# A change to a kernel

A Trainium2 kernel in Tile. Each change is traced through the code before it is run; then its result is given, and at the end why.

## The inputs

From the reference program:

~~~python
kernel_name = 'mk_conv_preact_d4_conv_nhwc192_1dd14b'
~~~

The reference program's inputs, by name, type and shape:

~~~text
x: float32 [8, 56, 56, 192]
L0_conv_p_w: float32 [576, 192]
L0_conv_p_b: float32 [576]
L0_conv_q_w: float32 [576, 192]
L0_conv_q_b: float32 [576]
L0_conv_v_w: float32 [576, 192]
L0_conv_v_b: float32 [576]
L0_conv_o_w: float32 [192, 576]
L0_conv_o_b: float32 [192]
L0_conv_slope: float32 [1, 576]
L0_conv_t1_w0: float32 [32, 1]
L0_conv_t1_b0: float32 [32]
L0_conv_t1_ws: float32 [3, 32, 32]
L0_conv_t1_bs: float32 [3, 32]
L0_conv_t1_wo: float32 [576, 32]
L0_conv_t1_bo: float32 [576]
L0_conv_t2_w0: float32 [32, 1]
L0_conv_t2_b0: float32 [32]
L0_conv_t2_ws: float32 [3, 32, 32]
L0_conv_t2_bs: float32 [3, 32]
L0_conv_t2_wo: float32 [576, 32]
L0_conv_t2_bo: float32 [576]
L1_conv_gamma: float32 [192]
L1_conv_beta: float32 [192]
L1_conv_w_qkv: float32 [192, 576]
L1_conv_b_qkv: float32 [576]
L1_conv_rel_table: float32 [169, 6]
L1_conv_w_proj: float32 [192, 192]
L1_conv_b_proj: float32 [192]
L1_conv_mask_matrix: float32 [64, 49, 49]
L2_conv_W_in: float32 [192, 384]
L2_conv_b_in: float32 [384]
L2_conv_conv_w: float32 [384, 1, 3, 3]
L2_conv_ln_g: float32 [384]
L2_conv_ln_b: float32 [384]
L2_conv_W_out: float32 [384, 192]
L2_conv_b_out: float32 [192]
L3_conv_dw_kernel: float32 [7, 7, 1, 192]
L3_conv_dw_bias: float32 [192]
L3_conv_ln_gamma: float32 [192]
L3_conv_ln_beta: float32 [192]
L3_conv_w0: float32 [192, 768]
L3_conv_b0: float32 [768]
L3_conv_w1: float32 [768, 192]
L3_conv_b1: float32 [192]
L3_conv_gamma: float32 [192]
~~~

## The kernel

This version passes the check below. Parts that the changes do not touch are left out, as marked.

~~~python
from contextlib import ExitStack
import numpy as np
import concourse.bass as bass
import concourse.tile as tile
from concourse import mybir
from concourse.masks import make_identity
from concourse._compat import with_exitstack
F32 = mybir.dt.float32
AF = mybir.ActivationFunctionType
ALU = mybir.AluOpType
AX = mybir.AxisListType
PSUM = bass.MemoryType.PSUM
DRAM = bass.MemoryType.DRAM
B, H, W, C = 8, 56, 56, 192
NT = H * W
HC = 96
TT = 392
NTT = NT // TT
D1 = 576
DCH = [(0, 128), (128, 128), (256, 128), (384, 128), (512, 64)]
NSUB = D1 // 64
PASSES = [((0, 1), (0, 1, 2, 3)), ((2, 3), (4, 5, 6, 7)), ((4,), (8,))]
DPERM = [128 * c + 32 * (s % 4) + i for cs, ss in PASSES[:2] for s in ss for c in cs for i in range(32)]
DPERM += range(512, D1)
HEADS, HD, WN = 6, 32, 49
IN_ORDER = {mybir.EngineType.PE, mybir.EngineType.Activation, mybir.EngineType.DVE}
C2 = 384
EXP = 768
NPAIR = H // 2
NB = NPAIR + 3
WS = 64
QR = 56 * 64
OP = 2 * WS
BAND = 4 * OP
BL = BAND + OP
CG = 16
# ... lines 37 to 40 left out
NH = NT // 2
NTH = NH // TT
PH = NPAIR // 2
_VECS = [
# ... lines 45 to 50 left out
VOFF = {}
NV = 0
# ... lines 53 to 55 left out
def _reversed(ap):
    dims = [list(d) for d in ap.ap]
    step, num = dims[-1]
    return bass.AP(ap.tensor, ap.offset + (num - 1) * step, dims[:-1] + [[-step, num]])
@with_exitstack
def kernel_body(ctx: ExitStack, tc: tile.TileContext, a: dict, out: bass.AP):
    nc = tc.nc
    nimg = a["x"].shape[0]
    const = ctx.enter_context(tc.tile_pool(name="const", bufs=1))
    dram = ctx.enter_context(tc.tile_pool(name="dram", bufs=1, space=DRAM))
    def load_halves(pool, src, name):
        t = pool.tile([128, 3, NH], F32, name=name)
        for s in range(2):
            nc.sync.dma_start(
                t[64 * s:64 * s + 64], src.rearrange("(j p) n -> p j n", p=64)[:, :, s * NH:(s + 1) * NH]
            )
        return t
    def resident(name, eng=nc.sync, pool=const):
        t = pool.tile(list(a[name].shape), F32, name=name + "_sb", bufs=1)
        eng.dma_start(t, a[name])
        return t
    vecs = resident("vecs")
    gmath = resident("gmath")
    def vec(name, i=0, rows=128):
        o = VOFF[name] + i
        return vecs[0:rows, o:o + 1]
    ident = const.tile([128, 128], F32, name="ident")
    make_identity(nc, ident)
    eps5 = const.tile([128, 1], F32, name="eps5")
    nc.gpsimd.memset(eps5, 1e-5)
    eps6 = const.tile([128, 1], F32, name="eps6")
    nc.gpsimd.memset(eps6, 1e-6)
    lsb = const.tile([128, 3], F32, name="lsb")
# ... lines 89 to 91 left out
    coef = [dram.tile([NSUB, 111, 64], F32, name=f"coef{i}") for i in range(2)]
    none = dram.tile([QR], F32, name="none")
    left, right = (dram.tile([(nimg * W + 64) * NSUB, QR], F32, name=n) for n in ("left", "right"))
    qv_row = lambda b, s: (b * NSUB + s) * W
    toep_row = lambda s: nimg * NSUB * W + 64 * s
    x1 = [dram.tile([C, NT], F32, name=f"x1_{b}") for b in range(nimg)]
    bmask = dram.tile([8, 128, 3 * 4 * 2 * WN], F32, name="bmask")
    zd = [dram.tile([OP, C, NB], F32, name=f"zd{b}") for b in range(nimg)]
    yd = [dram.tile([OP, C, NPAIR], F32, name=f"yd{b}") for b in range(nimg)]
    x2 = [dram.tile([C, NT], F32, name=f"x2_{b}") for b in range(nimg)]
    pd = [dram.tile([128, C2, P2], F32, name=f"pd{b}") for b in range(nimg)]
    md = [dram.tile([2 * W, C2, NPAIR], F32, name=f"md{b}") for b in range(nimg)]
    xd = [dram.tile([128, 3, NH], F32, name=f"xd{b}") for b in range(nimg)]
    def gn_piece(st, x, t):
        for j in range(3):
            nc.vector.bn_stats(st[:, j, t], x[:, j, bass.ts(t, TT)])
    def gn_aggregate(st, mv):
        for j in range(3):
            nc.vector.bn_aggr(mv[:, j, :], st[:, j].rearrange("p t s -> p (t s)"))
    def gn_finish(mv, sc, sh, pool, psum, ptag):
        n = mv.shape[1]
        def over_groups(v, name):
            if ptag == "mm":
                ps = psum.tile([128, 512], F32, name=name, tag="mm", bufs=3)
            elif ptag == "y":
                ps = psum.tile([128, TT], F32, name=name, tag="y")
            elif ptag == "gn":
                ps = psum.tile([128, 3], F32, name=name, tag="gn", bufs=1)
            else:
                ps = psum.tile([128, 2, 512], F32, name=name, tag=ptag)[:, 0]
# ... lines 122 to 129 left out
        mean = pool.tile([128, n, 3], F32, name="gh_mean")
        nc.vector.tensor_copy(mean, over_groups(mv[:, :, :, 0], "gh_m"))
        d = pool.tile([128, n, 3], F32, name="gh_d")
# ... lines 133 to 138 left out
        nc.vector.scalar_tensor_tensor(sh, mean, -1.0, sc, ALU.mult, ALU.mult)
    def run(steps):
        for _ in steps:
            pass
    def ln_pieces(st, yl, ns):
        for n in ns:
            nc.vector.bn_stats(st[:, n], yl[:, :, n])
    def ln_var(st, nch, pool):
        P, _, n, _ = st.shape
        new = lambda name: pool.tile([P, 2, PH], F32, name=name)[:, :, 0:n]
        mean, d, var = new("ln_mean"), new("ln_d"), new("ln_var")
        nc.vector.tensor_tensor(mean, st[:, :, :, 1], st[:, :, :, 4], ALU.add)
        nc.vector.tensor_tensor(d, st[:, :, :, 1], st[:, :, :, 4], ALU.subtract)
        nc.vector.tensor_tensor(d, d, d, ALU.mult)
        nc.vector.tensor_tensor(var, st[:, :, :, 2], st[:, :, :, 5], ALU.add)
        nc.vector.tensor_scalar(var, var, 1.0 / nch, None, ALU.mult)
        nc.vector.scalar_tensor_tensor(var, d, 0.25, var, ALU.mult, ALU.add)
        return mean, var
    def ln_rows(mean, var, eps, pool):
        P, _, n = var.shape
        new = lambda name: pool.tile([P, 2, PH], F32, name=name)[:, :, 0:n]
        rs, mr = new("ln_rs"), new("ln_mr")
        nc.scalar.activation(rs, var, AF.Sqrt, bias=eps[0:P])
        nc.vector.reciprocal(rs, rs)
        nc.vector.scalar_tensor_tensor(mr, mean, -0.5, rs, ALU.mult, ALU.mult)
        return rs, mr
    def in_halves(st):
        return st.rearrange("p (s n) k -> p s n k", s=2)
    def toeplitz_rows(psum, pool, rows):
        pos = pool.tile([32, 111], F32, name="pos", bufs=1)
        nc.scalar.dma_start(pos, a["pos"])
        wsT = pool.tile([32, 2, 3, 32], F32, name="wsT", bufs=1)
        nc.scalar.dma_start(wsT, a["wsT"])
        woT = pool.tile([32, 2, D1], F32, name="woT", bufs=1)
        nc.scalar.dma_start(woT, a["woT"])
        so = VOFF["slope"]
        pw = pool.tile([128, 5, 56], F32, name="pw", bufs=1)
# ... lines 176 to 187 left out
        dec = pool.tile([128, 5, 111], F32, name="dec", bufs=1)
# ... lines 189 to 191 left out
        for i in range(2):
            m = f"m{i + 1}_"
            h = pool.tile([32, 111], F32, name=f"h{i}")
# ... lines 195 to 197 left out
        for l in range(3):
            yield
            for i in range(2):
                ps = psum.tile([128, 2, 512], F32, name="hps", tag="qv")
                nc.tensor.matmul(ps[0:32, 0, 0:111], wsT[:, i, l, :], hs[i], start=True, stop=True)
                hs[i] = pool.tile([32, 111], F32, name=f"h{i}")
# ... lines 204 to 206 left out
        cts = [pool.tile([111, D1], F32, name=f"ct{i}", bufs=1) for i in range(2)]
        for c, (d0, M) in enumerate(DCH):
            yield
            cos = []
            for i in range(2):
                ps = psum.tile([128, 2, 512], F32, name="aps", tag="qv")
                nc.tensor.matmul(ps[0:M, 0, 0:111], woT[:, i, d0:d0 + M], hs[i], start=True, stop=True)
                co = pool.tile([128, 111], F32, name=f"co{i}")
# ... lines 215 to 219 left out
            for i in range(2):
                ps = psum.tile([128, 2, 512], F32, name="cps0", tag="qv")
# ... lines 222 to 225 left out
        zero = pool.tile([128, QR // 128], F32, name="zero", bufs=1)
# ... lines 227 to 229 left out
        def row(i, w0):
            nc.scalar.dma_start(
                parts[i][w0], coef[i][:, 55 - w0:111 - w0].rearrange("s l d -> s (l d)")
            )
        def zeros(i, k):
            nc.scalar.dma_start(parts[i][k], none.partition_broadcast(NSUB))
        rows += [lambda i=i, k=k: zeros(i, k) for i in range(2) for k in range(W, 64)]
        rows += [lambda i=i, w0=w0: row(i, w0) for i in range(2) for w0 in range(W)]
    def build_bias_mask(psum, pool, masks):
        rev = pool.tile([WN, WN], F32, name="rev", bufs=1)
        nc.gpsimd.dma_start(rev, a["rev49"])
        raw = pool.tile([WN, HEADS, WN], F32, name="raw", bufs=1)
# ... lines 242 to 249 left out
        bt = pool.tile([128, HEADS, WN], F32, name="bt", bufs=1)
        nc.vector.memset(bt, 0.0)
        bp = psum.tile([128, 2, 512], F32, name="bp", tag="qv")[0:WN, 0, 0:HEADS * WN]
# ... lines 253 to 256 left out
        def eighth(g):
            mk = pool.tile([128, 4, WN], F32, name="mk", bufs=1)
            nc.gpsimd.memset(mk, 0.0)
            for r in range(2):
                nc.gpsimd.dma_start(mk[64 * r:64 * r + WN], mask[g, r])
            bm = pool.tile([128, 3, 4, 2, WN], F32, name="bmt", bufs=1)
            for h in range(HEADS):
                nc.vector.tensor_tensor(
                    bm[:, h % 3, :, h // 3, :], mk, bt[:, h:h + 1, :].to_broadcast([128, 4, WN]), ALU.add
                )
            nc.gpsimd.dma_start(bmask[g], bm.rearrange("p a b c d -> p (a b c d)"))
        masks += [lambda g=g: eighth(g) for g in range(8)]
    def layer0_load(b, pool):
        x = pool.tile([128, 3, NH], F32, name="x0")
        nc.gpsimd.dma_start(x, a["x"][b])
        return x
    def layer0_in(b, x, pool, psum):
        sc, sh = scsh[:, b, 0], scsh[:, b, 1]
        st = pool.tile([128, 3, NTH, 6], F32, name="gh_st")
        for t in range(NTH):
            gn_piece(st, x, t)
        mv = pool.tile([128, 1, 3, 2], F32, name="gh_mv")
        gn_aggregate(st, mv[:, 0])
        run(gn_finish(mv, scsh[:, b:b + 1, 0], scsh[:, b:b + 1, 1], pool, psum, "qv"))
        xn = pool.tile([128, 3, NH], F32, name="xn0")
        for j in range(3):
            nc.vector.tensor_scalar(xn[:, j], x[:, j], sc[:, j:j + 1], sh[:, j:j + 1], ALU.mult, ALU.add)
        return xn
    def layer0_qv(b, xn, pool, psum, w_qv, b_qv, between):
# ... lines 286 to 288 left out
        for i in range(PH):
            qv = pool.tile([2 * W, 2, D1], F32, name="qv", bufs=3)
            for n in range(2):
                ns = slice(n * D1 // 2, (n + 1) * D1 // 2)
                ps = [psum.tile([2 * W, 2, 512], F32, name=f"qv{s}", tag="qv") for s in range(2)]
# ... lines 294 to 300 left out
                for s in range(2):
                    act = pool.tile([2 * W, 2, D1 // 2], F32, name="act", bufs=4)
# ... lines 303 to 305 left out
            for s in range(2):
# ... lines 307 to 311 left out
                for r in range(2):
# ... lines 313 to 315 left out
                    )
            for step in between[i]:
                step()
    def layer0_block(b, s, raws):
        raw = [raws.tile([128, QR], F32, name=n) for n in ("lt", "rt")]
        rows_qv, rows_t = qv_row(b, s), toep_row(s)
        for t, z, even, odd in ((raw[0], left, rows_t, rows_qv), (raw[1], right, rows_qv, rows_t)):
            one = z[even:even + 64]
            nc.sync.dma_start(
                t, bass.AP(one.tensor, one.offset, [[QR, 64], [(odd - even) * QR, 2], [1, QR]]),
            )
        return raw
    def layer0_operand(copy, raw, name, bufs, d0, nu, pool):
        c = pool.tile([128, 2, 8, W], F32, name=name, bufs=bufs)
        copy(c[:, 0:nu], raw.rearrange("p (w u d) -> p u d w", u=nu, d=64 // nu)[:, :, d0:d0 + 8])
        return c
    def layer0_products(op, nu, lc, rc):
        for i in range(8):
            for u in range(nu):
                nc.tensor.matmul(op[64 * u:64 * u + W, i, :], lc[:, u, i], rc[:, u, i], start=True, stop=True)
    def layer0_gate(g, chunks, o, x, xn, st, pool, psum, w_p, w_o):
        for t in range(NTH):
            ts = bass.ts(t, TT)
            gated = []
            for u, c in enumerate(chunks):
                d0, M = DCH[c]
                ps = psum.tile([128, 2, 512], F32, name="pj", bufs=1)
# ... lines 343 to 348 left out
                pp = pool.tile([128, 2, TT], F32, name=f"pp{u}", bufs=1)
                nc.scalar.activation(pp[0:M], ps[0:M, :, 0:TT], AF.Silu, bias=vec("p_b", c, M))
                ot = psum.tile([128, 2, 512], F32, name="ot", bufs=1)
# ... lines 352 to 361 left out
            for j in range(3):
                y = psum.tile([128, TT], F32, name="y")
# ... lines 364 to 377 left out
    def layer0_mix(pool, raws, psum, ops, w_p, w_o, loaded):
        def load(b):
            x = pool.tile([128, 3, NH], F32, name="x0")
            nc.sync.dma_start(x, a["x"][b])
            return x
        def normed(b, x):
            xn = pool.tile([128, 3, NH], F32, name="xn0", bufs=1)
            for j in range(3):
                nc.vector.tensor_scalar(
                    xn[:, j], x[:, j], scsh[:, b, 0, j:j + 1], scsh[:, b, 1, j:j + 1], ALU.mult, ALU.add
                )
            return xn
        def store(b, x):
            for s in range(2):
                nc.sync.dma_start(
                    x1[b].rearrange("(j p) n -> p j n", p=64)[:, :, s * NH:(s + 1) * NH], x[64 * s:64 * s + 64]
                )
        x, xn, gate, left_over, st = [load(0)], None, iter(()), 0, None
        todo = [
            (b, s, d0, len(chunks)) for b in range(nimg) for chunks, subs in PASSES for s in subs
# ... lines 398 to 401 left out
        def right_operand():
            i = len(rcs)
            if i < len(todo):
                b, s, d0, nu = todo[i]
                blocks.append(layer0_block(b, s, raws) if d0 == 0 else blocks[-1])
                rcs.append(layer0_operand(copies[i % 2], blocks[i][1], "rc", 3, d0, nu, pool))
        def left_operand():
            i = len(lcs)
            if i < len(todo):
                lcs.append(layer0_operand(nc.gpsimd.tensor_copy, blocks[i][0], "lc", 2, *todo[i][2:], pool))
# ... lines 412 to 415 left out
        for b in range(nimg):
            for g, (chunks, subs) in enumerate(PASSES):
                nu = len(chunks)
                groups = len(subs) * 64 // nu // 8
                done = [0, 0]
                def between():
                    done[0] += 1
                    while done[1] * groups < left_over * done[0]:
                        next(gate, None)
                        done[1] += 1
                o = pool.tile([120, H, 128], F32, name="o")
                for at in range(0, 64 // nu * len(subs), 8):
# ... lines 428 to 432 left out
                    n += 1
                    between()
                for _ in gate:
                    pass
                if g == 1 and b:
                    gn_aggregate(st, mv1[:, b - 1])
                if g == 1 and b == nimg - 1:
                    run(gn_finish(mv1[:, 0:b], scsh1[:, 0:b, 0], scsh1[:, 0:b, 1], pool, psum, "y"))
                if g == 0:
                    if b:
# ... lines 443 to 446 left out
                if g == 2:
                    st = pool.tile([128, 3, NTH, 6], F32, name="gh_st")
# ... lines 449 to 454 left out
    def layer1_weights(pool, psum):
        w_qkv = resident("w_qkv", nc.gpsimd, pool)
        w_proj = resident("w_proj", nc.gpsimd, pool)
        bq = pool.tile([HC, 2], F32, name="bq", bufs=1)
        bv = pool.tile([HC, 2], F32, name="bv", bufs=1)
        for which, t in ((0, bq), (2, bv)):
            ps = psum.tile([128, 512], F32, name="bias", tag="mm", bufs=3)
# ... lines 462 to 468 left out
            nc.vector.tensor_tensor(t, ps[0:HC, 0:2], vecs[0:HC, o:o + 2], ALU.add)
        nc.vector.tensor_scalar(bq, bq, HD ** -0.5, None, ALU.mult)
        bpr = pool.tile([128, 3], F32, name="bpr", bufs=1)
        ps = psum.tile([128, 512], F32, name="bias", tag="mm", bufs=3)
# ... lines 473 to 481 left out
        wg = pool.tile([128, 3, 3 * C], F32, name="wg", bufs=1)
        for j in range(3):
            nc.vector.tensor_scalar(wg[:, j], w_qkv[:, j], vec("g1", j), None, ALU.mult)
        nc.vector.tensor_scalar(wg[:, :, 0:C], wg[:, :, 0:C], HD ** -0.5, None, ALU.mult)
        return wg, bq, w_proj, bpr
    def rolled(dram_image, tile_image, store):
        d = dram_image.rearrange("(j p) (h w) -> p j h w", p=64, w=W)
        for s, h0, h1, r0 in ((0, 0, 28, 3), (1, 0, 25, 31), (1, 25, 28, 0)):
            for w0, w1, c0 in ((0, 53, 3), (53, 56, 0)):
                for j in range(3):
                    sb = tile_image[64 * s:64 * s + 64, j, h0:h1, w0:w1]
                    dr = d[:, j, r0:r0 + h1 - h0, c0:c0 + w1 - w0]
                    nc.sync.dma_start(dr, sb) if store else nc.sync.dma_start(sb, dr)
    def layer1_load(b, pool):
        x = pool.tile([128, 3, H // 2, W], F32, name="x1")
        rolled(x1[b], x, False)
        return x
    def layer1_norm(b, x, pool, psum, consts):
        ones2, ones32, sel = consts[4:]
        xr = pool.tile([128, 3 * NH + 16], F32, name="xr")
        nc.gpsimd.memset(xr[:, 3 * NH:], 0.0)
        xw = xr[:, 0:3 * NH].rearrange("p (j n) -> p j n", j=3)
        rs = pool.tile([128, TT], F32, name="rs1")
        yield xr
        sc, sh = scsh1[:, b, 0], scsh1[:, b, 1]
        for g in range(4):
# ... lines 508 to 514 left out
            mp = psum.tile([128, 512], F32, name="mean", tag="mm", bufs=3)[:, 0:TT]
# ... lines 516 to 519 left out
            sq = pool.tile([128, 3, TT], F32, name="sq")
            nc.scalar.activation(sq, xs, AF.Square)
            yield
            vp = psum.tile([128, 512], F32, name="vps", tag="mm", bufs=3)[32 * g:32 * g + 32, 0:TT]
# ... lines 524 to 529 left out
        for g in range(4):
            gs = bass.ts(g, TT)
            bp = psum.tile([128, 512], F32, name="rstd", tag="mm", bufs=3)[:, 0:TT]
# ... lines 533 to 536 left out
    def layer1_scores(g, xr, pool, psum, S, es, consts):
# ... lines 538 to 540 left out
        qk = [pool.tile([HC, 2, 2, TT], F32, name=f"qk{s}", bufs=1) for s in range(2)]
        for which in range(2):
            for m in range(2):
                ps = [psum.tile([128, 512], F32, name="qk_ps", tag="mm", bufs=3)[0:HC, 0:TT] for s in range(2)]
# ... lines 545 to 558 left out
        v = [pool.tile([128, 8, HC], F32, name=f"v{s}") for s in range(2)]
        for w4 in range(0, 8, 4):
            ps = [psum.tile([128, 512], F32, name="v_ps", tag="mm", bufs=3)[:, 0:4 * HC] for s in range(2)]
# ... lines 562 to 577 left out
        for s in range(2):
            bm = pool.tile([128, 24, WN], F32, name="bm")
# ... lines 580 to 592 left out
            mx = pool.tile([128, 24], F32, name="mx")
# ... lines 594 to 596 left out
            sm = pool.tile([128, 24], F32, name="sm")
# ... lines 598 to 601 left out
    def layer1_mix(g, x, v, pool, psum, es, consts):
        w_proj, bpr = consts[2:4]
        oa = []
        for s in range(2):
            e = es[g % 2][s]
            et = pool.tile([128, 12, 128], F32, name="et")
            for i in range(3):
                tp = psum.tile([128, 512], F32, name="et_ps", tag="et", bufs=2)
# ... lines 610 to 619 left out
            o = pool.tile([HC, 2, TT], F32, name=f"oa{s}", bufs=1)
            po = [psum.tile([128, 512], F32, name="po", tag="mm", bufs=3)[0:HC, 0:TT] for _ in range(2)]
# ... lines 622 to 638 left out
        for j in range(3):
            ps = psum.tile([128, 512], F32, name="pr", tag="mm", bufs=3)[:, 0:TT]
# ... lines 641 to 648 left out
    def layer2_in(b, pool, xpool, psum, w_in, b_in):
        x = xpool.tile([128, 3, R2, W], F32, name="x2")
# ... lines 651 to 656 left out
        xn = pool.tile([128, 3, R2, 64], F32, name="xn2")
# ... lines 658 to 664 left out
        pt = pool.tile([128, C2, P2], F32, name="pt")
        nh = R2 // 2
        for i in range(nh):
            ns = 2 if i + nh < P2 else 1
            ps = psum.tile([128, 2, 512], F32, name="pin")
# ... lines 670 to 680 left out
    def layer2_mix():
        band = a["band2"]
        with ExitStack() as st:
            pool = st.enter_context(tc.tile_pool(reuse_waits="tile", name="mx", bufs=2))
            psum = st.enter_context(tc.tile_pool(reuse_waits="tile", name="mxp", bufs=2, space=PSUM))
            ema = resident("ema", nc.gpsimd, pool)
            NG = nimg * NPAIR
            dec = pool.tile([128, CG2 * nimg, NPAIR], F32, name="dec2", bufs=1)
# ... lines 689 to 691 left out
            def load(g):
                cs = slice(g * CG2, (g + 1) * CG2)
                wt = pool.tile([128, CG2, 256], F32, name="wt2")
                nc.sync.dma_start(
                    wt, bass.AP(band.tensor, band.offset + g * CG2 * BL2, [[1, 128], [BL2, CG2], [1, 256]])
                )
                zc = pool.tile([128, nimg, CG2, P2], F32, name="zc2")
                for b in range(nimg):
                    nc.sync.dma_start(zc[:, b], pd[b][:, cs])
                return wt, zc
            def front(c4, wt, zc, loc, rows, sums):
                ps = psum.tile([128, 2, 512], F32, name="cv2")
# ... lines 704 to 710 left out
                loc, rows, sums = (z[:, c4:c4 + 4].rearrange("p c z -> p (c z)") for z in (loc, rows, sums))
                pair = lambda z: z.rearrange("p (j z) -> p j z", j=2)
                nc.scalar.copy(pair(loc), ps[:, :, 0:2 * NG])
                for r in range(2):
# ... lines 715 to 724 left out
            def back(c4, yc, loc, rows, sums):
                ps = psum.tile([2 * W, 2, 512], F32, name="mx2")
# ... lines 727 to 733 left out
                for i in range(2):
# ... lines 735 to 738 left out
                    else:
                        nc.scalar.copy(dst, src)
            loaded, now, n = [load(0)], None, C2 // CG2
            for g in range(n + 1):
                if g + 1 < n:
                    loaded.append(load(g + 1))
                yc = pool.tile([2 * W, nimg, CG2, NPAIR], F32, name="yc2") if g else None
                following = [pool.tile([128, CG2, NG], F32, name=z) for z in ("loc", "rows", "sums")] if g < n else None
# ... lines 747 to 755 left out
    def layer2_load(b, pool):
        ml = pool.tile([2 * W, C2, NPAIR], F32, name="ml")
        nc.sync.dma_start(ml, md[b])
        return ml, pool.tile([2 * W, NPAIR, 6], F32, name="ln_st")
    def layer2_norm(k, ml, rs, mr, pool, psum):
# ... lines 761 to 763 left out
        y = pool.tile([128, 3, 2, 8 * W], F32, name="y2")
        for s in range(2):
            yt = pool.tile([2 * W, 4, C2], F32, name="yt2")
# ... lines 767 to 773 left out
            for m in range(3):
                tp = psum.tile([128, 4, 2 * W], F32, name="tp2")
# ... lines 776 to 782 left out
    def layer2_out(k, y, x, psum, w_out, between):
        n0 = 4 * k
        nt = 2 * W * min(4, PH - n0)
        for j in range(3):
            ps = psum.tile([128, 512], F32, name="po2")
# ... lines 788 to 794 left out
            nc.vector.scalar_tensor_tensor(xs, ps[:, 0:nt], vec("b_out", j), xs, ALU.add, ALU.add)
            between()
    def layer3_in(b, x, zp, pool, psum):
        sc = pool.tile([128, 1, 3], F32, name="sc3")
        sh = pool.tile([128, 1, 3], F32, name="sh3")
        st = pool.tile([128, 3, NTH, 6], F32, name="gh_st")
        mv = pool.tile([128, 1, 3, 2], F32, name="gh_mv")
# ... lines 802 to 806 left out
        finish = gn_finish(mv, sc, sh, pool, psum, "gn")
        next(finish)
        yield
        run(finish)
        for j in range(3):
            nc.gpsimd.tensor_scalar(
# ... lines 813 to 816 left out
        def to(dst, src, eng):
            if eng:
                nc.scalar.copy(dst, src)
            else:
                nc.vector.tensor_copy(dst, src)
        for j in range(3):
            zt = pool.tile([OP, 64, NB], F32, name="zt")
            nc.gpsimd.memset(zt[:, :, 0:1], 0.0)
            nc.gpsimd.memset(zt[:, :, NB - 1:NB], 0.0)
            for g, m0 in enumerate(range(0, PH + 1, 4)):
                yield
                tp = psum.tile([OP, 4, 2, 64], F32, name="zps")
# ... lines 829 to 842 left out
    def convolve(first, dwb):
        band = a["band"]
        with ExitStack() as st:
            pool = st.enter_context(tc.tile_pool(reuse_waits="tile", name="cv", bufs=2))
            psum = st.enter_context(tc.tile_pool(reuse_waits="tile", name="cvp", bufs=3, space=PSUM))
            for g in range(C // CG):
                cs = slice(g * CG, g * CG + CG)
                wt = pool.tile([OP, CG, BAND], F32, name="wt")
# ... lines 851 to 853 left out
                zc = pool.tile([OP, nimg, CG, NB], F32, name="zc")
                for b in range(nimg):
                    nc.sync.dma_start(zc[:, b], zd[b][:, cs])
                yc = pool.tile([OP, nimg, CG, NPAIR], F32, name="yc")
                for c4 in range(0, CG, 4):
                    ps = psum.tile([OP, 2, 512], F32, name="cps")
# ... lines 860 to 879 left out
    def layer3_load(b, pool):
        yl = pool.tile([OP, C, NPAIR], F32, name="yl")
        nc.sync.dma_start(yl, yd[b])
        return yl
    def add_bias(y, dwb):
        nc.gpsimd.tensor_tensor(y, y, dwb.unsqueeze(2).to_broadcast(list(y.shape)), ALU.add)
    def layer3_image(b, pool):
        x = pool.tile([128, 3, NH], F32, name="x3")
        nc.sync.dma_start(x, xd[b])
        return x
    def layer3_norm(yl, pool, psum, dwb):
        y = pool.tile([128, 3, NH], F32, name="y3")
        yield y
        st = pool.tile([OP, NPAIR, 6], F32, name="ln_st")
        first = dwb is None
        if not first:
            for n in range(0, NPAIR, 7):
                add_bias(yl[:, :, n:n + 7], dwb)
            for k in range(5):
                yield
                ln_pieces(st, yl, range(NPAIR * k // 5, NPAIR * (k + 1) // 5))
            rows = ln_var(in_halves(st), C, pool)
            yield
            rs, mr = ln_rows(*rows, eps6, pool)
        def scaled(i0):
            yt = pool.tile([OP, 4, 3, 2, 64], F32, name="yt3")
            for i in range(min(4, PH - i0)):
                for s in range(2):
                    k = i if first else i0 + i
                    nc.vector.tensor_scalar(
                        yt[:, i, :, s], yl[:, :, PH * s + i0 + i].rearrange("p (j c) -> p j c", j=3),
                        rs[:, s, k:k + 1], mr[:, s, k:k + 1], ALU.mult, ALU.add,
                    )
            return yt
        ready = None
        for i0 in range(0, PH + 4, 4):
            yield
            if i0 < PH:
                if first:
                    ns = slice(i0, min(i0 + 4, PH))
                    ln_pieces(st, yl, [PH * s + n for s in range(2) for n in range(ns.start, ns.stop)])
                    rs, mr = ln_rows(*ln_var(in_halves(st)[:, :, ns], C, pool), eps6, pool)
                following = scaled(i0)
            if ready is not None:
                i1 = i0 - 4
                ni = min(4, PH - i1)
                for j in range(3):
                    tp = psum.tile([128, 4, OP], F32, name="tp3")
                    for i in range(ni):
                        nc.tensor.transpose(
                            tp[:, i], ready[:, i, j].rearrange("p s c -> p (s c)"), ident[0:OP, 0:OP]
                        )
                    src = tp[:, 0:ni].rearrange("p i (s w) -> p i s w", s=2)
                    dims = [list(z) for z in src.ap]
                    src = bass.AP(
                        src.tensor, src.offset + OP - 1,
                        [dims[0], dims[1], [-dims[2][0], 2], [-dims[3][0], W]],
                    )
                    dst = y[:, j, 2 * W * i1:2 * W * (i1 + ni)].rearrange("p (i s w) -> p i s w", s=2, w=W)
                    nc.scalar.activation(dst, src, AF.Identity, bias=vec("be3", j), scale=vec("g3", j))
            ready = following
    def layer3_out(b, y, x, pool, psum, between):
        for t in range(NTH):
            ts = bass.ts(t, TT)
            hid = pool.tile([128, 6, 2, TT], F32, name="hid")
            for m in range(6):
                ps = psum.tile([128, 2, 512], F32, name="ph")
                for j in range(3):
                    for s in range(2):
                        nc.tensor.matmul(
                            ps[:, s, 0:TT], w0[64 * s:64 * s + 64, j, m * 128:(m + 1) * 128],
                            y[64 * s:64 * s + 64, j, ts], start=(j == 0), stop=(j == 2),
                        )
                nc.scalar.activation(hid[:, m], ps[:, :, 0:TT], AF.Gelu, bias=vec("b0", m))
                if m % 2:
                    between()
            for j in range(3):
                ps = psum.tile([128, TT], F32, name="po3")
                for m in range(6):
                    for s in range(2):
                        nc.tensor.matmul(
                            ps[64 * s:64 * s + 64], w1[:, m, 64 * j:64 * j + 64], hid[:, m, s],
                            start=(m == 0), stop=(m == 5),
                        )
                z = pool.tile([128, TT], F32, name="z3")
                nc.scalar.activation(z, ps, AF.Identity, bias=lsb[:, j:j + 1], scale=vec("ls", j))
                xs = x[:, j, ts]
                nc.vector.tensor_tensor(xs, xs, z, ALU.add)
            for s in range(2):
                o0 = s * NH + t * TT
                nc.sync.dma_start(
                    out[b].rearrange("(j p) n -> p j n", p=64)[:, :, o0:o0 + TT], x[64 * s:64 * s + 64, :, ts]
                )
    scsh, scsh1, scsh2 = (const.tile([128, nimg, 2, 3], F32, name=n) for n in ("scsh", "scsh1", "scsh2"))
    mv1, mv2 = (const.tile([128, nimg, 3, 2], F32, name=n) for n in ("mv1", "mv2"))
    raws = ExitStack()
    blocks = raws.enter_context(tc.tile_pool(reuse_waits="tile", name="raws", bufs=2, side="right"))
    with ExitStack() as st:
        pool = st.enter_context(tc.tile_pool(reuse_waits="tile", name="qv", bufs=2))
        psum = st.enter_context(tc.tile_pool(reuse_waits="tile", name="qvp", bufs=4, space=PSUM))
        w_qv = resident("w_qv", nc.scalar, pool)
        b_qv = pool.tile([2 * W, 2, D1], F32, name="b_qv", bufs=1)
        nc.scalar.dma_start(b_qv.rearrange("p a d -> p (a d)"), a["b_qv"].partition_broadcast(2 * W))
        tz = st.enter_context(tc.tile_pool(reuse_waits="tile", name="tz", bufs=2))
        x = layer0_load(0, pool)
        xn = layer0_in(0, x, pool, psum)
        rows, masks = [], []
        coefs, bias = toeplitz_rows(psum, tz, rows), build_bias_mask(psum, tz, masks)
        def pop(todo, n=1):
            for _ in range(min(n, len(todo))):
                todo.pop(0)()
        for b in range(nimg):
            between = {i: [lambda i=i: pop(rows, 2 if i % 3 == 1 else 1)] for i in range(PH)}
            if b == 0:
                for i in range(PH):
                    between[i].insert(0, lambda: [next(coefs, None) for _ in range(2)])
                between[10].append(lambda: next(bias, None))
            elif b == 1:
                between[6].append(lambda: next(bias, None))
                between[12].append(lambda: pop(masks))
            if b:
                between[9].append(lambda: pop(masks))
            ahead = []
            if b + 1 < nimg:
                x = layer0_load(b + 1, pool)
                between[4].append(lambda: ahead.append(layer0_in(b + 1, x, pool, psum)))
            layer0_qv(b, xn, pool, psum, w_qv, b_qv, between)
            xn = ahead[0] if ahead else None
        pop(rows, len(rows))
        pop(masks, len(masks))
    with ExitStack() as st:
        pool = st.enter_context(tc.tile_pool(reuse_waits="tile", name="mix", bufs=2))
        psum = st.enter_context(tc.tile_pool(reuse_waits="tile", name="mixp", bufs=2, space=PSUM))
        w_p = resident("w_p", nc.gpsimd, pool)
        w_o = resident("w_o", nc.gpsimd, pool)
        ops = [psum.tile([128, 8, H], F32, name=f"op{k}", bufs=1) for k in range(2)]
        for op in ops:
            nc.vector.memset(op, 0.0)
        images, x = ExitStack(), []
        def loaded():
            raws.close()
            xpool = images.enter_context(tc.tile_pool(reuse_waits="tile", name="l1x", bufs=3, side="right"))
            x.append(xpool)
            x.extend(layer1_load(b, xpool) for b in range(min(2, nimg)))
        layer0_mix(pool, blocks, psum, ops, w_p, w_o, loaded)
    with ExitStack() as st:
        pool = st.enter_context(tc.tile_pool(reuse_waits="tile", name="l1", bufs=2))
        psum = st.enter_context(tc.tile_pool(reuse_waits="tile", name="l1p", bufs=1, space=PSUM))
        consts = layer1_weights(pool, psum)
        ones2 = pool.tile([128, 128], F32, name="ones2", bufs=1)
        ones32 = pool.tile([128, 32], F32, name="ones32", bufs=1)
        sel = pool.tile([128, 128], F32, name="sel", bufs=1)
        nc.gpsimd.memset(ones2, 0.0)
        nc.gpsimd.memset(ones32, 0.0)
        for s in range(2):
            nc.gpsimd.memset(ones2[64 * s:64 * s + 64, 64 * s:64 * s + 64], 1.0 / C)
            nc.gpsimd.memset(ones32[64 * s:64 * s + 64, 16 * s:16 * s + 16], 1.0 / C)
        nc.gpsimd.dma_start(sel, a["sel"])
        S = psum.tile([128, 24, 64], F32, name="S")
        nc.vector.memset(S, 0.0)
        es = [[pool.tile([128, 24, 64], F32, name=f"e{k}{s}", bufs=1) for s in range(2)] for k in range(2)]
        for e in es[0] + es[1]:
            nc.gpsimd.memset(e, 0.0)
        consts = (*consts, ones2, ones32, sel)
        xpool = x.pop(0)
        steps = layer1_norm(0, x[0], pool, psum, consts)
        xr = [next(steps)]
        for _ in steps:
            pass
        values = layer1_scores(0, xr[0], pool, psum, S, es, consts)
        plan = [(1, 1, 1), (1, 1, 2), (1, 2, 1), (0, 1, 2)]
        gn = []
        last = slice(nimg - 1, nimg)
        for b in range(nimg):
            gn.append(pool.tile([128, 3, NTH, 6], F32, name="gh_st"))
            steps = layer1_norm(b + 1, x[b + 1], pool, psum, consts) if b + 1 < nimg else iter(())
            for g in range(4):
                if g == 2 and b + 2 < nimg:
                    x.append(layer1_load(b + 2, xpool))
                if g == 1 and b == 0:
                    run(gn_finish(mv1[:, last], scsh1[:, last, 0], scsh1[:, last, 1], pool, psum, "mm"))
                if g == 1 and b:
                    gn_aggregate(gn[b - 1], mv2[:, b - 1])
                if g == 1 and b == nimg - 1:
                    run(gn_finish(mv2[:, 0:b], scsh2[:, 0:b, 0], scsh2[:, 0:b, 1], pool, psum, "mm"))
                first, second, third = plan[g]
                for _ in range(first):
                    ahead = next(steps, None)
                    if ahead is not None:
                        xr.append(ahead)
                for _ in range(second):
                    next(steps, None)
                following = None
                if g < 3 or b + 1 < nimg:
                    following = layer1_scores((g + 1) % 4, xr[b + (g == 3)], pool, psum, S, es, consts)
                for _ in range(third):
                    next(steps, None)
                layer1_mix(g, x[b], values, pool, psum, es, consts)
                values = following
                gn_piece(gn[b], x[b].rearrange("p j h w -> p j (h w)"), g)
            for _ in steps:
                pass
            rolled(x2[b], x[b], True)
        gn_aggregate(gn[nimg - 1], mv2[:, nimg - 1])
    images.close()
    with ExitStack() as st:
        xpool = st.enter_context(tc.tile_pool(reuse_waits="tile", name="l2x", bufs=2, side="right"))
        pool = st.enter_context(tc.tile_pool(reuse_waits="tile", name="l2i", bufs=2))
        psum = st.enter_context(tc.tile_pool(reuse_waits="tile", name="l2ip", bufs=4, space=PSUM))
        w_in = resident("w_in", nc.gpsimd, pool)
        b_in = resident("b_in", nc.gpsimd, pool)
        for b in range(nimg):
            layer2_in(b, pool, xpool, psum, w_in, b_in)
            if b == nimg - 3:
                run(gn_finish(mv2[:, last], scsh2[:, last, 0], scsh2[:, last, 1], pool, psum, "pin"))
    layer2_mix()
    with ExitStack() as st:
        pool = st.enter_context(tc.tile_pool(reuse_waits="tile", name="l2o", bufs=2))
        psum = st.enter_context(tc.tile_pool(reuse_waits="tile", name="l2op", bufs=2, space=PSUM))
        w_out = resident("w_out", nc.gpsimd, pool)
        zp = pool.tile([128, 3, H // 2 + 2, WS], F32, name="zp", bufs=1)
        nc.gpsimd.memset(zp, 0.0)
        ml = [layer2_load(b, pool) for b in range(min(2, nimg))]
        x = [load_halves(pool, x2[0], "x2o")]
        ln_pieces(ml[0][1], ml[0][0], range(NPAIR))
        rows = ln_rows(*ln_var(in_halves(ml[0][1]), C2, pool), eps5, pool)
        y = layer2_norm(0, ml[0][0], *rows, pool, psum)
        steps = iter(())
        for b in range(nimg):
            slot = [0]
            def between():
                i, slot[0] = slot[0], slot[0] + 1
                if b + 1 < nimg and i < 8:
                    ln_pieces(ml[b + 1][1], ml[b + 1][0], range(NPAIR * i // 8, NPAIR * (i + 1) // 8))
                if b + 1 < nimg and i == 7:
                    following.append(ln_var(in_halves(ml[b + 1][1]), C2, pool))
                for _ in range(1 if i < 5 else 2):
                    next(steps, None)
            following = []
            for k in range(4):
                if k < 3:
                    ahead = layer2_norm(k + 1, ml[b][0], *rows, pool, psum)
                elif b + 1 < nimg:
                    rows = ln_rows(*following[0], eps5, pool)
                    ahead = layer2_norm(0, ml[b + 1][0], *rows, pool, psum)
                if k == 2 and b + 1 < nimg:
                    x.append(load_halves(pool, x2[b + 1], "x2o"))
                if k == 3 and b + 2 < nimg:
                    ml.append(layer2_load(b + 2, pool))
                layer2_out(k, y, x[b], psum, w_out, between)
                y = ahead
            run(steps)
            nc.sync.dma_start(xd[b], x[b])
            steps = layer3_in(b, x[b], zp, pool, psum)
        run(steps)
    with ExitStack() as st:
        lpool = st.enter_context(tc.tile_pool(reuse_waits="tile", name="l3y", bufs=2, side="right"))
        dwb = lpool.tile([OP, C], F32, name="dwb", bufs=1)
        nc.gpsimd.dma_start(dwb, a["dw_b"].partition_broadcast(OP))
        yl = [lpool.tile([OP, C, NPAIR], F32, name="yl")]
        convolve(yl[0], dwb)
        pool = st.enter_context(tc.tile_pool(reuse_waits="tile", name="l3o", bufs=2))
        psum = st.enter_context(tc.tile_pool(reuse_waits="tile", name="l3op", bufs=2, space=PSUM))
        w0 = resident("w0", nc.gpsimd, pool)
        w1 = resident("w1", nc.gpsimd, pool)
        x = [layer3_image(0, pool)]
        if nimg > 1:
            yl.append(layer3_load(1, lpool))
        st.enter_context(tc.manual_schedule(engines=IN_ORDER))
        steps = layer3_norm(yl[0], pool, psum, None)
        y = [next(steps)]
        run(steps)
        for b in range(nimg):
            if b + 2 < nimg:
                yl.append(layer3_load(b + 2, lpool))
            if b + 1 < nimg:
                steps = layer3_norm(yl[b + 1], pool, psum, dwb)
                y.append(next(steps))
                x.append(layer3_image(b + 1, pool))
            layer3_out(b, y[b], x[b], pool, psum, lambda: next(steps, None))
            run(steps)
def _lay_out(inp):
    f = {k: np.asarray(v) for k, v in inp.items()}
    def cols(v, p, n):
        o = np.zeros((128, n), np.float32)
        v = np.concatenate([v, np.zeros(p * n - v.size, np.float32)])
        o[:p] = v.reshape(n, p).T
        return o
    def both(v):
        return np.tile(v.reshape(3, 64).T, (2, 1))
    l0 = lambda n: f["L0_conv_" + n]
    l1 = lambda n: f["L1_conv_" + n]
    l2 = lambda n: f["L2_conv_" + n]
    l3 = lambda n: f["L3_conv_" + n]
    v = {
        "p_b": cols(l0("p_b"), 128, 5), "slope": cols(l0("slope").reshape(-1)[DPERM], 128, 5),
        "bo1": cols(l0("t1_bo")[DPERM], 128, 5), "bo2": cols(l0("t2_bo")[DPERM], 128, 5), "o_b": both(l0("o_b")),
        "g1": both(l1("gamma")), "be1": both(l1("beta")),
        "bq": cols(l1("b_qkv")[0:C], HC, 2), "bv": cols(l1("b_qkv")[2 * C:], HC, 2), "bpr": both(l1("b_proj")),
        "g2": cols(l2("ln_g"), 128, 3), "be2": cols(l2("ln_b"), 128, 3), "b_out": both(l2("b_out")),
        "g3": both(l3("ln_gamma")), "be3": both(l3("ln_beta")),
        "b0": cols(l3("b0"), 128, 6), "b1": both(l3("b1")), "ls": both(l3("gamma")),
    }
    for i in (1, 2):
        v[f"m{i}_w0"] = cols(l0(f"t{i}_w0").reshape(-1), 32, 1)
        v[f"m{i}_b0"] = cols(l0(f"t{i}_b0"), 32, 1)
        v[f"m{i}_bs"] = cols(l0(f"t{i}_bs").reshape(-1), 32, 3)
    band = np.zeros((C, BL), np.float32)
    for i in range(7):
        band[:, 124 + WS * i:131 + WS * i] = l3("dw_kernel")[i, :, 0].T
    band2 = np.zeros((C2, BL2), np.float32)
    for i in range(3):
        band2[:, 126 + 64 * i:129 + 64 * i] = l2("conv_w")[:, 0, i]
    at = 127 - (64 * np.arange(2)[:, None] + np.arange(W))
    eye, near = np.eye(W), 0.6 ** np.abs(np.arange(W)[:, None] - np.arange(W))
    ema = np.zeros((128, 2, 2, W))
    for r in range(2):
        for s in range(2):
            ema[at[r], 0, s] = (1.1 * eye + 0.1 * near) if r == s else -eye / 6.0
            ema[at[r], 1, s] = 0.1 * 0.6 ** (1 - s if r else s) * eye
    b_in = np.zeros((2, 64, 3, 2, C2), np.float32)
    b_in[:, 0:W] = l2("b_in")
    b_in[0, :, 0, 0] = 0.0
    b_in[1, :, 2, 1] = 0.0
    lag = np.arange(111) - 55
    halves = lambda w: w.reshape(2, HC, -1).transpose(1, 0, 2)
    blocks = lambda w: w.reshape(-1, 128, w.shape[-1]).transpose(1, 0, 2)
    w_o = np.concatenate([l0("o_w").T, np.zeros((64, C), np.float32)])
    sel = np.zeros((4, 2, 16, 2, 64), np.float32)
    sel[:, 0, 0, 0] = sel[:, 1, 0, 1] = 1.0
    sel = sel.reshape(128, 128)
    twice = lambda w: np.tile(w.reshape((3, 64) + w.shape[1:]).swapaxes(0, 1), (2,) + (1,) * w.ndim)
    group = np.arange(C) // 6
    gmath = np.where(group[:, None] == group, 1.0 / 12.0, 0.0).reshape(3, 64, 3, 64).transpose(1, 0, 2, 3)
    return {k: np.ascontiguousarray(z) for k, z in {
        "band": band, "dw_b": l3("dw_bias"),
        "x": f["x"].reshape(-1, 2, NH, 3, 64).transpose(0, 1, 4, 3, 2).reshape(-1, 128, 3, NH),
        "vecs": np.concatenate([v[n] for n, _ in _VECS], axis=1),
        "pos": np.broadcast_to(np.where(lag >= 0, lag, -56 - lag), (32, 111)).astype(np.float32),
        "rev49": np.eye(WN, dtype=np.float32)[::-1],
        "gmath": np.tile(gmath, (2, 1, 1, 2)).reshape(128, 9, 128)[:, [0, 1, 3, 4, 5, 7, 8]].astype(np.float32),
        "w_p": twice(l0("p_w").T), "w_qv": twice(np.stack([l0("q_w").T[:, DPERM], l0("v_w").T[:, DPERM]], axis=1)),
        "b_qv": np.concatenate([l0("q_b")[DPERM], l0("v_b")[DPERM]]),
        "w_o": blocks(w_o),
        "wsT": np.stack([l0("t1_ws"), l0("t2_ws")]).transpose(3, 0, 1, 2),
        "woT": np.stack([l0("t1_wo").T[:, DPERM], l0("t2_wo").T[:, DPERM]], axis=1),
        "w_qkv": twice(l1("w_qkv")), "w_proj": halves(l1("w_proj")), "sel": sel,
        "rel": l1("rel_table")[::-1].T, "mask": l1("mask_matrix"),
        "w_in": twice(l2("W_in")), "b_in": b_in.reshape(128, 3, 2, C2), "band2": band2,
        "ema": ema.reshape(128, 2, 2 * W).astype(np.float32), "w_out": blocks(l2("W_out")),
        "w0": twice(l3("w0")), "w1": blocks(l3("w1")),
    }.items()}
def kernel(**inputs):
    import concourse.bacc as _bacc
    from concourse.bass_utils import run_bass_kernel_spmd as _run
    nc = _bacc.Bacc("TRN2", target_bir_lowering=False, num_devices=1)
    laid = _lay_out(inputs)
    arrays, args = {}, {}
    for name, v in laid.items():
        arrays[f"in_{name}_dram"] = v
        args[name] = nc.dram_tensor(f"in_{name}_dram", v.shape, F32, kind="ExternalInput").ap()
    out = nc.dram_tensor("out_0_dram", (B, C, NT), F32, kind="ExternalOutput").ap()
    with tile.TileContext(nc) as tc:
        kernel_body(tc, args, out)
    r = _run(nc, [arrays], core_ids=[0])
    got = np.asarray(r.results[0]["out_0_dram"])
    return np.ascontiguousarray(got.transpose(0, 2, 1)).reshape(B, H, W, C)
~~~

## The check

Each version is built for the chip and then run in the instruction-level simulator with its race detector on. The run must end, and the outputs must be finite and agree with the reference within bounds. A version can fail by a data race, a semaphore race, a deadlock, NaN or inf, wrong values, a read of memory that it has not written, or a refusal by the build. The simulator fills memory that was never written with NaN and refuses most reads of bytes that still belong to an earlier tile. Tile gives a tile its slot at its first write; tiles of one tag take their slots in the order in which the code first writes them, while other ready work may be reordered; a deadlock over slots is found when the kernel is built. The race detector takes semaphore waits and drains, with what follows from them, as order. Queue order serves between TensorE's matmuls and transposes, except in the row-tile case below; on another engine it does not order a compute instruction's write after an earlier compute instruction's read, whatever the distance. It also counts as data races, when nothing orders them, two engines on one PSUM bank and 32-partition quadrant, reads included; two matmuls from different row tiles of one tiling mode into one bank and quadrant; and two Pool instructions in which different Q7 cores both read or both write the same 16 partitions, the cores being counted from each operand's start partition. A wait on an engine's compute instruction covers its earlier compute instructions. Most reads of SBUF or PSUM bytes last written under another tensor's name are refused, padding included.

## Change 1, to the kernel above

~~~diff
--- before.py
+++ after.py
@@ -1146,9 +1146,12 @@
         if nimg > 1:
             yl.append(layer3_load(1, lpool))
         st.enter_context(tc.manual_schedule(engines=IN_ORDER))
-        steps = layer3_norm(yl[0], pool, psum, None)
-        y = [next(steps)]
-        run(steps)
+        own, steps = layer3_norm(yl[0], pool, psum, None), iter(())
+        y = [next(own)]
+        next(own), next(own)
+        def between():
+            next(own, None)
+            next(steps, None)
         for b in range(nimg):
             if b + 2 < nimg:
                 yl.append(layer3_load(b + 2, lpool))
@@ -1156,7 +1159,7 @@
                 steps = layer3_norm(yl[b + 1], pool, psum, dwb)
                 y.append(next(steps))
                 x.append(layer3_image(b + 1, pool))
-            layer3_out(b, y[b], x[b], pool, psum, lambda: next(steps, None))
+            layer3_out(b, y[b], x[b], pool, psum, between)
             run(steps)
 def _lay_out(inp):
     f = {k: np.asarray(v) for k, v in inp.items()}
~~~

### Trace

1. Hunks in order.
 - Hunk 1 replaces the full run of image 0's norm generator. `own` now holds `layer3_norm(yl[0], pool, psum, None)` and `steps` starts as an empty iterator. `y = [next(own)]` is followed by two more `next(own)`. A new `between()` advances `own` and then `steps`. Tags touched: `y3`, `ln_st`, `yt3`, the `ln_*` tiles and PSUM `tp3`.
 - Hunk 2 passes `between` to `layer3_out` in place of the lambda on `steps`. Shapes do not change.

2. Constants: `NPAIR = H // 2` = 28, `PH` = 14, `NH` = 1568, `TT` = 392, `NTH` = 4. The loop `for i0 in range(0, PH + 4, 4)` has `i0` = 0, 4, 8, 12, 16, with a `yield` at the head of each trip.

3. Closure question: does `between` see the right `steps`? It reads the variable of `kernel_body`, which the loop rebinds with `steps = layer3_norm(yl[b + 1], ...)` before `layer3_out`. The name `own` is not rebound. The later images' generators are therefore advanced as before, and binding is sound.

4. How far does `own` get before the loop?
 - First `next`: allocates `y3` and stops at `yield y`. Nothing is written.
 - Second `next`: makes `st`, skips the `if not first` part, sets `ready = None`, enters `i0` = 0 and stops at that head `yield`. No instruction is issued.
 - Third `next`: runs the body of `i0` = 0: `ln_pieces`, `ln_rows`, `following = scaled(0)`. `if ready is not None` is false, so there is no transpose and no activation. `ready = following`, then it stops at the `yield` of `i0` = 4.
 After all three, `yt3` holds pairs 0 to 3, while `y3` has no write at all.

5. Who writes `y3`? Only `nc.scalar.activation(dst, src, AF.Identity, ...)`, with `dst = y[:, j, 2 * W * i1:2 * W * (i1 + ni)]`. Body `i0` = 4 writes columns 0:448, `i0` = 8 writes 448:896, `i0` = 12 writes 896:1344 and `i0` = 16 writes 1344:1568.

6. When does `between` run in `layer3_out`? It runs after the Gelu under `if m % 2`, hence after m = 1, 3 and 5 of each `t`. Calls 1 to 3 fall in t = 0 and call 4 in t = 1 after m = 1. Call 1 issues body 4, call 2 body 8, call 3 body 12, call 4 body 16.

7. First reads of `y3`: with t = 0, m = 0, the matmul takes `y[64 * s:64 * s + 64, j, ts]`, columns 0:392. The m = 0 and m = 1 groups, 2 × 6 matmuls, are traced before call 1. Could the scheduler put the writer first? The only writer is traced later, so the tracked relation is write after read, and `manual_schedule(engines=IN_ORDER)` names PE, Activation and DVE. The transposes feeding that writer are also later on TensorE. Nothing supplies these bytes: `y3` has no memset and no DMA. The read therefore precedes any write of `y3`, on every schedule.

8. What do those bytes hold? Pool `l3o` opens after earlier pools have closed, so its space either carries an earlier tile's data or was never written. Either way the matmul's moving operand is not owned by a write under the `y3` name, and the read is one the check refuses. Had it gone through, the Gelu of m = 0 and 1 would carry junk into `hid` and the output.

9. Remaining reads of image 0. t = 0, m = 2 comes after call 1 and finds columns 0:448 written. t = 1 needs 392:784, written by calls 1 and 2. t = 2 needs 784:1176, written by calls 2 and 3. t = 3 needs 1176:1568, written by calls 3 and 4. All of these are covered, so only the first two `m` groups are exposed.

10. Tag rotation: could `yt3` or `ln_st` with two bufs interlock between `own` and `steps`? `own` is exhausted at call 4. `steps` is then still in its five `ln_pieces` pieces; its first `scaled` comes after `yield` and `ln_rows`, at call 8. The `yt3` uses do not interleave. `ln_st` has one tile per generator, two slots, so it fits. `yl[0]` is held longer, and `layer3_load(2, lpool)` waits only for the `scaled` reads in calls 1 to 3, which need no data from it. No cycle arises here.

11. Forecast: the certain fault is the matmul of t = 0, m = 0 reading `y3` columns 0:392 one generator step before the activation first writes them. It needs no timing accident. The lead is one `next(own)` short, and the run should stop at a read of unwritten or foreign bytes, ahead of any NaN in the output.

Verdict before the run: it reads memory that it has not written, or goes out of bounds (chance of passing: 3 in 100).

### Result

The version read memory that it had not written, or went out of bounds.

~~~text
RuntimeError: Attempt to read data for sbuf tensor y3_42393 (id: 2647) accessed memory that's potentially conflicting with
  - wt_42277 (line 850, id: 2640)
~~~

## Trying a fix

Steps 7, 8 and 11 found this fault: `y3_42393` (id 2647) is read before its first write, over bytes last held by `wt_42277` (id 2640, line 850), the `wt` of `convolve`. The repair needs a fourth advance of `own`, which issues body `i0` = 4.

~~~diff
--- before.py
+++ after.py
@@ -1149,5 +1149,5 @@
         own, steps = layer3_norm(yl[0], pool, psum, None), iter(())
         y = [next(own)]
-        next(own), next(own)
+        next(own), next(own), next(own)
         def between():
             next(own, None)
~~~

Body 4 now writes columns 0:448 before t = 0 reads 0:392. Calls 1 to 3 issue bodies 8, 12 and 16, so all 1568 columns are written before t = 1. No tile or space is added. The remaining risk is `layer3_load(2, lpool)`, traced before the last reads of `yl[0]`, whose slot it takes; the failing version already passed the build with that order, so the weight is small. Chance of passing: 90 in 100.

The patched version passed the check.

The pass confirms that one more advance supplies `y3` for t = 0, and that the slots of `yl` and `yt3` still work out; the patched version was not run on a chip. The patch cures the fault by placing the first write of `y3` ahead of its first reader. It gives up a part of the change: body 4 is issued before `layer3_out`, and three pieces remain interleaved instead of four.

## Why change 1 failed

The deciding rule is in the check: most reads of bytes that still belong to an earlier tile, or were never written, are refused, and the read of a matmul's moving operand is one of them.

In the kernel before the change, `run(steps)` finished image 0's generator before the loop, so all of `y3` was written ahead of its first matmul.

On a chip the order in the code settles it: the matmuls precede the write in program order, so stale convolution weights would enter the Gelu and the output (not run).

The trace in hindsight. The forecast was right. Steps 4 to 7 decided it, and they hold. The column ranges of step 5 hold when recounted, as does call 8 for the first `scaled` of `steps`.

Step 10 is false in "waits only for the `scaled` reads in calls 1 to 3": with `first` true, `ln_pieces` reads `yl[0]` in those same calls too, and the body of `i0` = 0 has read it before them. The conclusion of no cycle is unaffected.

The message settles step 8's alternative: the space had held an earlier tile. The patched version, which keeps the interleaving with one more piece done ahead, also shows that this tag rotation builds without deadlock. No deciding step rested on left-out lines.

To carry over. When a generator that was run to the end is interleaved with its consumer instead, count the `next` calls up to the first write of the consumed tile. Compare the columns written by then with those the consumer reads before its first callback, and do the same for the reads that follow each later callback.
